# A change to a kernel

A Trainium2 kernel in Tile. Each change is traced through the code before it is run; then its result is given, and at the end why.

## The inputs

The reference program's inputs, by name, type and shape:

~~~text
x: float32 [8, 256, 512]
fside_S2_0: float32 [256]
ctx_2048: float32 [8, 256, 512]
mask_BxSx4224_bf0: bool [8, 256, 1056]
L0_attn_Wq: float32 [512, 512]
L0_attn_Wk: float32 [128, 512]
L0_attn_Wv: float32 [128, 512]
L0_attn_Wo: float32 [512, 512]
L0_attn_lambda_q1: float32 [16]
L0_attn_lambda_k1: float32 [16]
L0_attn_lambda_q2: float32 [16]
L0_attn_lambda_k2: float32 [16]
L0_attn_ln_w: float32 [32]
L0_xattn_k: float32 [32, 512]
L0_ffn_gate_up_proj: float32 [8, 704, 512]
L0_ffn_down_proj: float32 [8, 512, 352]
L0_ffn_router_w: float32 [8, 512]
L1_attn_w_qkv: float32 [1536, 512]
L1_attn_w_o: float32 [512, 512]
L1_xattn_wq: float32 [512, 512]
L1_xattn_wk: float32 [512, 512]
L1_xattn_wv: float32 [512, 512]
L1_xattn_wo: float32 [512, 512]
L1_ffn_W_gate: float32 [16, 512]
L1_ffn_W_qkv: float32 [1536, 512]
~~~

## The kernel

This version passes the check below. Parts that the changes do not touch are left out, as marked.

~~~python
import math
from bisect import insort
from contextlib import ExitStack
import concourse.bass as bass
import concourse.tile as tile
from concourse import mybir
from concourse._compat import with_exitstack
from concourse.masks import make_identity
F32 = mybir.dt.float32
BF16 = mybir.dt.bfloat16
AF = mybir.ActivationFunctionType
ALU = mybir.AluOpType
AX = mybir.AxisListType
PSUM = bass.MemoryType.PSUM
P = 128
B, S, D = 8, 256, 512
NT = B * S // P
TPG = 4
NG = NT // TPG
GT = TPG * P
KB = D // P
EPS = 1e-5
FAR = 1.0e30
# ... lines 24 to 34 left out
PH = NT // 2
NE = (PH * 2 * P - E * (P - 1) - 1) // P + 1
VB = 64
NV = (NT - TPG) * P // VB + H1
@with_exitstack
def decoder_kernel(ctx: ExitStack, tc: tile.TileContext, a: dict, out: bass.AP):
# ... lines 41 to 46 left out
    def x_tiles(pool):
        return [pool.tile([P, D], F32, tag=f"x{t}", name=f"x{t}") for t in range(NT)]
    rt = ctx.enter_context(tc.tile_pool(name="m_rt", bufs=1))
# ... lines 50 to 68 left out
    xd = dram.tile([NT, P, D], F32, tag="xd", name="xd")
# ... lines 70 to 99 left out
    def load_w(slot, at, src, cols, behind=None):
# ... lines 101 to 185 left out
    def turned_group(work, pools, g, bufs=1):
# ... lines 187 to 192 left out
    def add_norm_later(work, t, ps, at):
        r = work.tile([P, D], F32, tag="row", name="res", bufs=3)
        nc.vector.tensor_tensor(r, ps, x[t], ALU.add)
        at(1, "mid", norm_later(x[t], r, lambda f: at(0, "end", f)))
# ... lines 197 to 209 left out
    def diff_attention():
# ... lines 211 to 232 left out
        load_x(range(TPG, NT))
# ... lines 234 to 266 left out
        def prepare(work, pools, g, at, here):
# ... lines 268 to 301 left out
                need = turns[:2] + [(0, keys(batches[0]))]
                need += [(3, steps) for _, steps in turns[2:]]
                need += [(8, keys(batches[1])), (9, values_steps)]
            for b, tokens in enumerate(batches):
                for c, first in enumerate((0, 1, 4, 5)):
                    block = feature_block(pools, qT, xT, wq, 0, c, HD0**-0.5, tokens)
                    need.append((8 * b + first, block))
            need.sort(key=lambda piece: piece[0])
            if g == NG - 1:
                for t in range(2):
                    load_context(work, t)
                for t in range(NT):
                    slot = 16 * g + 6 + t
                    at(slot - here, "fill", [(TR, lambda t=t: turn_context(work, pools, t))])
            return (
                need,
                lambda rows, c, at, n: qT[rows, c // 4 * 2 + c % 2, at : at + n],
                lambda rows, c, at, n: kz[rows, c // 2 % 2, at : at + n],
                lambda k, h: v[:, k, 32 * (h % 4) : 32 * (h % 4) + 32],
            )
        cx = {}
        def load_context(work, t):
            cx[t] = work.tile([P, D], F32, tag="cx", name="cx")
            nc.sync.dma_start(out=cx[t], in_=cin[:, t, :])
        def turn_context(work, pools, t):
            c = work.tile([P, KB, P], F32, tag="cT", name="cT")
            turned(pools, c, cx.pop(t))
            nc.sync.dma_start(out=ctx_d[:, :, t * P : (t + 1) * P], in_=c)
            if t + 2 < NT:
                load_context(work, t + 2)
        def gather(work, pools, at, yT, n, c, o, r):
            k = c // 2 % 2 * 2 + c // 4
            y = yT[:, k, :]
            if c % 2 == 0:
                nc.vector.tensor_tensor(y, o, r, ALU.mult)
                return
            d = work.tile([P, S], F32, tag="second", name="second")
            nc.vector.scalar_tensor_tensor(d, o, nlam, r, ALU.mult, ALU.mult)
            nc.gpsimd.tensor_tensor(y, y, d, ALU.add)
            if n < B - 1:
                return
            sq = squares(n)[:, k, :]
            def sums():
                ps = pools.tile([P, 2, 4], F32, tag="mm", name="ps_ss")
                for i in range(2):
                    nc.tensor.matmul(
                        ps[:, i, :], lhsT=sq[:, i * P : (i + 1) * P], rhs=quad, start=True, stop=True
                    )
                rr = small.tile([P, 2 * 4], F32, tag="rr", name="rr")
                nc.vector.tensor_scalar(
                    rr, ps.rearrange("p i t -> p (i t)"), 1.0 / 32, EPS, ALU.mult, ALU.add
                )
                wide = work.tile([P, 2 * 4, 32], F32, tag="wide2", name="wide2")
                at(0, "end", lambda: nc.gpsimd.tensor_tensor(rr, rr, neg_half[:, :8], ALU.pow))
                at(1, "mid", lambda: nc.scalar.copy(wide, rr.unsqueeze(2).broadcast_to([P, 8, 32])))
                at(1, "fill", [(TR / 2, lambda: scale(wide))])
            def scale(wide):
                pt = pools.tile([P, 2, P], F32, tag="mm", name="pt_rr")
                for i in range(2):
                    nc.tensor.transpose(
                        pt[:, i, :], wide[:, 4 * i : 4 * i + 4, :].rearrange("p t d -> p (t d)"), ident
                    )
                nc.vector.tensor_tensor(y, y, pt.rearrange("p i q -> p (i q)"), ALU.mult)
                if k == 1:
                    last.extend(out_tile(work, pools, 2 * n + i, yT, at) for i in range(2))
                    for steps in last:
                        at(0, "fill", steps[: KB - 1])
                elif k == KB - 1:
                    for steps in last:
                        at(0, "fill", steps[KB - 1 :])
            at(1, "mid", lambda: nc.scalar.activation(sq, y, AF.Square))
            at(1, "fill", [(0.4, sums)])
        last = []
        def squares(n):
            n = n % 2 * KB * S
            return w[:, n : n + KB * S].rearrange("p (k s) -> p k s", k=KB)
        def out_tile(work, pools, t, yT, at):
            return out_block(pools, yT, t % 2, wo, lambda ps: add_norm_later(work, t, ps, at))
        def finish(work, pools, t0, yT, at):
            cost = 2 * (0.4 + TR + KB * MM)
# ... lines 382 to 387 stand in the diff
            nc.vector.tensor_copy(
                quads.rearrange("p (r t) -> p r t", r=8), quad.unsqueeze(1).broadcast_to([P, 8, 4])
            )
            means = work.tile([P, S], F32, tag="means", name="means", bufs=1)
            def sums():
                ps = pools.tile([P, S], F32, tag="mm", name="ps_ss")
                for k in range(KB):
                    nc.tensor.matmul(
                        ps[32 * k : 32 * k + 32, :],
                        lhsT=quads,
                        rhs=sq[:, k, :],
                        start=True,
                        stop=True,
                    )
                nc.vector.tensor_scalar(means, ps, 1.0 / 32, EPS, ALU.mult, ALU.add)
                at(0, "end", norms)
            def norms():
                pt = pools.tile([P, 2, P], F32, tag="mm", name="pt_ss")
                for i in range(2):
                    nc.tensor.transpose(pt[:, i, :], means[:, i * P : (i + 1) * P], ident)
                rr = work.tile([P, 2, H0], F32, tag="rrs", name="rr")
                nc.vector.tensor_copy(
                    rr.rearrange("p i (k t) -> p i k t", k=KB),
                    pt.rearrange("p i (k r t) -> p i k r t", k=KB, t=4)[:, :, :, 0],
                )
                roots(0, rr[:, 0, :])
                at(apart, "end", lambda: roots(1, rr[:, 1, :]))
            def roots(i, rr):
                def widen():
                    wide[i] = work.tile([P, H0, 32], F32, tag="wide", name="wide")
                    nc.scalar.copy(wide[i], rr.unsqueeze(2).broadcast_to([P, H0, 32]))
                def root(half):
                    r = rr[:, 8 * half : 8 * half + 8]
                    nc.gpsimd.tensor_tensor(r, r, neg_half[:, :8], ALU.pow)
                root(0)
                at(apart - 1, "end", lambda: root(1)) if apart > 1 else root(1)
                at(apart, "end", widen)
                at(apart + 1, "fill", [(TR, lambda: scaled(i))])
            def scaled(i):
                pt = pools.tile([P, KB, P], F32, tag="mm", name="pt_rr")
                for k in range(KB):
                    nc.tensor.transpose(
                        pt[:, k, :],
                        wide[i][:, 4 * k : 4 * k + 4, :].rearrange("p t d -> p (t d)"),
                        ident,
                    )
# ... lines 434 to 441 stand in the diff
    def long_conv(router, load_experts, xh, ch, ps_t, meanwhile):
        skip = a["fside_S2_0"]
        with ExitStack() as st:
            work = st.enter_context(
                tc.tile_pool(name="c_work", bufs=2, side="right", reuse_waits="tile")
            )
            psum = st.enter_context(tc.tile_pool(name="c_ps", bufs=6, space=PSUM))
            sk = work.tile([P, S], F32, tag="skip", name="skip", bufs=1)
            nc.sync.dma_start(out=sk, in_=skip.unsqueeze(0).broadcast_to([P, S]))
            tokens = ctx_d.rearrange("p k (b i s) -> p k b i s", b=B, i=2)
            for i in range(2):
                for k in range(KB):
                    nc.sync.dma_start(out=ch[i][:, k], in_=tokens[:, k, :, i, :])
            def turn(t):
                transpose(ps_t, xh[t % 2][:, :, t // 2, :], x[t])
            for t in range(0, NT, 2):
                turn(t)
            route = router(work)
            shape = [P, B, NHEAD, NHEAD]
            for h in range(NH):
                i, at = divmod(h * NHEAD, P)
                hs = slice(at, at + NHEAD)
                xv, cv = xh[i], ch[i]
                wt = work.tile([P, D], F32, tag="wt", name="wt", bufs=3)
                nc.sync.dma_start(out=wt, in_=toeplitz(h))
                if h == 2:
                    load_experts()
                kv = work.tile([P, KB, B, NHEAD, NHEAD], F32, tag="kv", name="kv")
                for k in range(KB):
                    (nc.gpsimd if k == KB - 1 else nc.vector).tensor_tensor(
                        kv[:, k],
                        xv[:, k, :, hs].unsqueeze(2).broadcast_to(shape),
                        cv[:, k, :, hs].unsqueeze(3).broadcast_to(shape),
                        ALU.mult,
                    )
                u = work.tile([P, KB, B, NHEAD], F32, tag="u", name="u")
                nc.gpsimd.tensor_tensor(u, xv[:, :, :, hs], cv[:, :, :, hs], ALU.mult)
                nc.gpsimd.tensor_tensor(
                    u,
                    u,
                    sk[:, h * NHEAD : (h + 1) * NHEAD].unsqueeze(1).unsqueeze(1).broadcast_to([P, KB, B, NHEAD]),
                    ALU.mult,
                )
                us = work.tile([P, KB, B], F32, tag="us", name="us")
                nc.vector.tensor_reduce(us, u, AX.X, ALU.add)
                r = work.tile([P, KB, B, NHEAD], F32, tag="r", name="r")
                nc.gpsimd.tensor_tensor(
                    r,
                    cv[:, :, :, hs],
                    us.unsqueeze(3).broadcast_to([P, KB, B, NHEAD]),
                    ALU.mult,
                )
                nc.gpsimd.tensor_tensor(r, r, xv[:, :, :, hs], ALU.add)
                yc = work.tile([P, KB, B, NHEAD], F32, tag="yc", name="yc")
                for lb in range(KB):
                    ps = psum.tile([P, B, NHEAD, NHEAD], F32, tag="y", name="ps_y")
                    project(
                        ps,
                        lambda k: wt[:, (lb - k) * P : (lb - k + 1) * P],
                        lambda k: kv[:, k],
                        n=lb + 1,
                    )
                    z = work.tile([P, B, NHEAD, NHEAD], F32, tag="z", name="z", bufs=3)
                    nc.vector.tensor_tensor(
                        z, ps, cv[:, lb, :, hs].unsqueeze(2).broadcast_to(shape), ALU.mult
                    )
                    nc.vector.tensor_reduce(yc[:, lb], z, AX.X, ALU.add)
                nc.gpsimd.tensor_tensor(xv[:, :, :, hs], r, yc, ALU.add)
                if h < 2:
                    for t in range(h * PH + 1, (h + 1) * PH, 2):
                        turn(t)
                    if h == 1:
                        x_first.close()
                if h == NH // 2 - 1:
                    tiles, choose, send, table = route(ps_t, xv, i)
                    for f in tiles:
                        f(work)
                    for f in (choose, send, table, meanwhile):
                        f()
            return route(ps_t, xh[1], 1)
# ... lines 522 to 528 left out
        at = pool.tile([P, m], F32, tag="fm_at", name="fm_at")
# ... lines 530 to 556 left out
    def experts(rt):
# ... lines 558 to 581 left out
        before = rt.tile([P, P], F32, tag="before", name="before")
# ... lines 583 to 585 left out
        v12 = rt.tile([P, 2, NT], F32, tag="v12", name="v12")
        slots = rt.tile([P, 2, NT], mybir.dt.int32, tag="slots", name="slots")
# ... lines 588 to 607 left out
        def router(work, rows_late):
# ... lines 609 to 613 left out
            nc.gpsimd.affine_select(
# ... lines 615 to 617 left out
                fill=0.0,
# ... lines 619 to 631 left out
            def route(ps_t, xv, half):
                tiles = list(range(half, NT, 2))
# ... lines 634 to 645 left out
                v1 = v12[:, 0, half:NT:2]
                v2 = v12[:, 1, half:NT:2]
# ... lines 648 to 709 left out
                def send():
# ... lines 711 to 717 left out
                    for j, oj in enumerate((o1, o2)):
# ... lines 719 to 721 left out
                        nc.vector.tensor_copy(slots[:, j, half:NT:2], sj)
# ... lines 723 to 750 left out
        def block_table(ps_t, counts, half):
# ... lines 752 to 756 left out
            full = rt.tile([P, NT], F32, tag="full", name="full")
            blk = rt.tile([P, NB], F32, tag="blk", name="blk")
# ... lines 759 to 770 left out
            c = rt.tile([P, E, NT], F32, tag="c_n", name="c_n")
            shape = [P, E, NT]
# ... lines 773 to 782 left out
            end = t8("end")
            nc.vector.tensor_copy(end[:, 0:1], nb[:, 0:1])
            for e in range(1, E):
                nc.vector.tensor_tensor(
                    end[:, e : e + 1], end[:, e - 1 : e], nb[:, e : e + 1], ALU.add
                )
            first = t8("first")
            nc.vector.tensor_tensor(first, end, nb, ALU.subtract)
# ... lines 791 to 795 left out
            nc.vector.tensor_tensor(c, end.unsqueeze(1).broadcast_to(shape), bb, ALU.is_le)
# ... lines 797 to 804 left out
            if half == 1:
                tables["count"] = rt.tile([P, 1], mybir.dt.int32, tag="i_count", name="i_count")
                nc.vector.tensor_copy(tables["count"], end[:, E - 1 : E])
# ... lines 808 to 827 left out
            nc.vector.tensor_scalar(row, row, float(NT), float(P), ALU.min, ALU.mult)
# ... lines 829 to 1018 left out
    def causal_attention(name, prepare, finish, upb=KB, gather=None):
# ... lines 1020 to 1025 left out
        with ExitStack() as st:
# ... lines 1027 to 1040 left out
            for i in range(2):
                neg.append(work.tile([P, 3, 4, upb], F32, tag=f"neg{i}", name="neg", bufs=1))
# ... lines 1043 to 1045 left out
            take = work.tile([P, upb], BF16, tag="take", name="take", bufs=1)
            with nc.allow_low_precision("zeros and ones"):
                nc.vector.tensor_reduce(
                    take, pick[:, : 3 * upb].rearrange("p (t c) -> p c t", t=3), AX.X, ALU.add
                )
            groups, negT, pT, yT = {}, {}, {}, {}
            def unit(u):
                return u // upb // 2, u // upb % 2, u % upb
            def maxima(u):
# ... lines 1055 to 1071 left out
                nc.gpsimd.affine_select(
# ... lines 1073 to 1075 left out
                    fill=-FAR,
# ... lines 1077 to 1080 left out
                return lambda: nc.vector.tensor_reduce(
                    neg[u // upb % 2][:, :, :, c], d, AX.X, ALU.max, negate=True
                )
            def split(n):
                rest = neg[n % 2]
                nc.vector.tensor_tensor(rest[:, 1], rest[:, 1], rest[:, 2], ALU.min)
                rest = rest[:, 0:2]
                for i in range(3):
                    t = terms[n % 2][:, :, :, i * upb : (i + 1) * upb]
                    nc.vector.tensor_copy(t, rest)
                    if i < 2:
                        less = work.tile([P, 2, 4, upb], F32, tag="less", name="less")
                        nc.vector.tensor_tensor(less, rest, t, ALU.subtract)
                        rest = less
            def turn(n):
                ps = pools.tile([P, 2, P], F32, tag="mm", name="ps_n")
                for i in range(2):
                    for s in range(4):
                        nc.tensor.matmul(
                            ps[32 * s : 32 * s + 32, i, :],
                            lhsT=terms[n % 2][:, i, s, :],
                            rhs=ident_b,
                            start=True,
                            stop=True,
                        )
                negT[n] = work.tile([P, S], BF16, tag="negT", name="negT")
                nc.scalar.copy(negT[n], ps.rearrange("p i c -> p (i c)"))
            def weights(u):
                g, b, c = unit(u)
                q, k, _ = groups[g]
                ps = ps_sc.tile([P, 4, D], F32, tag="sc", name="ps_k")
                block = ps[:, :, : 3 * P].rearrange("p s (j q) -> p s j q", j=3)
                for j in range(2):
                    at = 1 if j else slice(0, 3, 2)
                    for s in range(4):
                        rows = slice(32 * s, 32 * s + 32)
                        nc.tensor.matmul(
                            block[:, s, at, :],
                            lhsT=k(rows, c, b * S + j * P, P),
                            rhs=q(rows, c, b * S + j * P, P * (2 - j)),
                            start=True,
                            stop=False,
                        )
                    for s in range(4):
                        rows = slice(32 * s, 32 * s + 32)
                        nc.tensor.matmul(
                            block[:, s, at, :],
                            lhsT=take[rows, c : c + 1].broadcast_to([32, P]),
                            rhs=negT[u // upb][rows, j * P :],
                            start=False,
                            stop=True,
                        )
                p = pT[u] = work.tile([P, 4, 4, P], F32, tag="pT", name="pT")
                nc.scalar.activation(p[:, 0:3].rearrange("p j s q -> p s j q"), block, AF.Exp)
                nc.gpsimd.affine_select(
                    out=p[:, 0:2].rearrange("p j s q -> p (j s) q"),
                    in_=p[:, 0:2].rearrange("p j s q -> p (j s) q"),
                    compare_op=ALU.is_ge,
                    fill=0.0,
                    base=0,
                    pattern=[[0, 8], [1, P]],
                    channel_multiplier=-1,
                )
                if u < units - upb:
                    nc.gpsimd.tensor_tensor(p[:, 3], p[:, 1], p[:, 2], ALU.add)
            def products(u):
                g, b, c = unit(u)
                v = groups[g][2]
                p = pT.pop(u)
                late = u >= units - upb
                spare = late and u % 2
                ps = (pools if spare else ps_pv).tile(
                    [P, 2, S], F32, tag="mm" if spare else "pv", name="ps_pv"
                )
                for j in range(2):
                    for s in range(4):
                        nc.tensor.matmul(
                            ps[32 * s : 32 * s + 32, 0, j * P :],
                            lhsT=v(2 * b + j, 4 * c + s),
                            rhs=p[:, 1, s, :] if j else p[:, 0:3:2, s, :],
                            start=(j == 0),
                            stop=(j == 1),
                        )
                def divided():
                    first = p[:, 0:3:2] if late else p[:, 0:4:3]
                    for j in range(2 if late else 1):
                        for s in range(4):
                            nc.tensor.matmul(
                                ps[32 * s : 32 * s + 32, 1, j * P :],
                                lhsT=ones_v,
                                rhs=p[:, 1, s, :] if j else first[:, :, s, :],
                                start=(j == 0),
                                stop=(j == 1 or not late),
                            )
# ... lines 1175 to 1181 stand in the diff
                        nc.vector.tensor_tensor(yT[u // upb][:, c, :], ps[:, 0, :], r, ALU.mult)
                return divided
            upg = 2 * upb
            units = upg * NG
            wait = upb + 1
            lag = wait + 1
            now = [0]
            events = {}
            queue, after, current = [], [], []
            due = [0]
            def at(slots, place, f):
                if place == "due mid":
                    at(slots, "mid", lambda: insort(queue, f, key=lambda piece: piece[0]))
                elif place == "fill":
                    after.append((now[0] + slots, f))
                    after.sort(key=lambda piece: piece[0])
                else:
                    events.setdefault((now[0] + slots, place), []).append(f)
            def happen(place):
                for f in events.pop((now[0], place), []):
                    f()
            def fill(budget):
                while budget > 0.3:
                    if not current:
                        if after and after[0][0] <= now[0]:
                            due[0] = units + 99
                            current.extend(after.pop(0)[1])
                        elif queue:
                            due[0], steps = queue.pop(0)
                            current.extend(steps)
                        else:
                            return 0.0
                    c, f = current.pop(0)
                    f()
                    budget -= c
                return budget
            def begin(g):
                pieces, *groups[g] = prepare(work, pools, g, at, now[0])
                queue.extend((upg * g + slot, steps) for slot, steps in pieces)
                queue.sort(key=lambda piece: piece[0])
            def need(slot):
                spent = 0.0
                while (current and due[0] <= slot) or (queue and queue[0][0] <= slot):
                    while current:
                        c, f = current.pop(0)
                        f()
                        spent += c
                    if queue and queue[0][0] <= slot:
                        due[0], steps = queue.pop(0)
                        current.extend(steps)
                return spent
            def pressure(u):
                total = most = 0.0
                begun = [(due[0], current)] if current and due[0] < units + 99 else []
                for slot, steps in begun + queue:
                    total += sum(c for c, _ in steps)
                    most = max(most, total / max(1, slot - u))
                return most
            def sums(u):
                if not lag <= u < units + lag:
                    return lambda: None
                divided = products(u - lag)
                def rest():
                    nonlocal per_batch
                    divided()
                    if (u - lag) % upb == upb - 1:
                        n = (u - lag) // upb
                        per_batch = finish(work, pools, 2 * n, yT.pop(n), at)
                return rest
            begin(0)
            need(0)
            if name == "r":
                start.close()
                st.enter_context(tc.manual_schedule(engines=engines))
            per_batch = 0.0
            left = 0.0
            for u in range(units + lag + 2):
                now[0] = u
                happen("start")
                rate = max(2.4, pressure(u) + per_batch / upb)
                if u < units:
                    largest = maxima(u)
                    short = max(0.0, min(0.8, rate - 1.8))
                    if rate > 2.7:
# ... lines 1266 to 1275 stand in the diff
                    if u and u % upb == 0:
                        turn(u // upb - 1)
                    left = fill(left + MM)
                    largest()
                    if u % upb == upb - 1:
                        split(u // upb)
                else:
                    if u < units + wait:
                        weights(u - wait)
                    sums(u)()
                    happen("mid")
                    left = fill(left + rate) - need(u + 1)
                    if u == units:
                        turn(B - 1)
                happen("end")
            while after or current or events:
                now[0] += 1
                happen("start")
                happen("mid")
                fill(9.0)
                happen("end")
    def feature_block(pools, r, xT, w, at, c, scale=1.0, tokens=slice(0, GT)):
        cs = slice(at + c * P, at + (c + 1) * P)
        n = tokens.stop - tokens.start
        return product_steps(
            lambda: pools.tile([P, n], F32, tag="mm", name="ps_f"),
            lambda k: w[:, k, cs],
            lambda k: xT[0][:, k, tokens],
            lambda ps: nc.scalar.mul(r[:, c, tokens], ps, scale),
            MM * n / GT,
        )
    def token_block(pools, xT, w, at, ti, done, wide=False):
        return product_steps(
            lambda: pools.tile([P, D], F32, tag="mm", name="ps_t"),
            lambda k: xT[0][:, k, ti * P : (ti + 1) * P],
            lambda k: w[:, k, at : at + D],
            done,
            wide=wide,
        )
    def out_block(pools, yT, i, w, done):
        return product_steps(
            lambda: pools.tile([P, D], F32, tag="mm", name="ps_o"),
            lambda k: yT[:, k, i * P : (i + 1) * P],
            lambda k: w[:, k, :],
            done,
        )
    def self_weights(w, behind):
        return load_w(w, 0, a["L1_attn_w_qkv"], 3 * D, behind), load_w(
            w, 3 * D * KB, a["L1_attn_w_o"], D, behind
        )
    def self_attention(wqkv, wo, arrive):
        with tc.manual_schedule(engines={mybir.EngineType.DVE, mybir.EngineType.Pool}):
            first = [arrive(t) for t in range(2)]
            for load, _, _ in first:
                load()
            roots = []
            for _, add, _ in first:
                add(roots.append)
            for root, (_, _, norm) in zip(roots, first):
                root()
                norm()
        def prepare(work, pools, g, at, here):
            qT = work.tile([P, KB, GT], F32, tag="qT", name="qT")
            kT = work.tile([P, KB, GT], F32, tag="kT", name="kT")
            v = work.tile([P, TPG, D], F32, tag="v", name="v_s")
            xT, turns = turned_batches(work, pools, g)
            def arriving(t, slot, place):
                load, add, norm = arrive(t)
                at(slot - here, place, load)
                at(slot - here + 1, "mid", lambda: add(lambda f: at(0, "end", f)))
                at(slot - here + 2, "mid", norm)
            def value(ti, slot):
                return slot, token_block(
                    pools, xT, wqkv, 2 * D, ti, lambda ps: nc.scalar.copy(v[:, ti, :], ps)
                )
            hold = {(0, 1): 2, (1, 0): 5, (1, 1): 6}
            need = []
            for b in range(2):
                tokens = slice(b * S, (b + 1) * S)
                pieces = [(b * KB - (2 if g else 1), steps) for _, steps in turns[2 * b : 2 * b + 2]]
# ... lines 1356 to 1365 left out
                if g == 0 and b == 1:
                    for t in range(2, TPG):
                        arriving(t, 0, ("start", "end")[t % 2])
                if (g, b) in hold:
                    for slot, steps in pieces:
                        at(hold[g, b] - here, "due mid", (2 * KB * g + slot, steps))
# ... lines 1372 to 1374 left out
            if g + 1 < NG:
                for ti in range(TPG):
                    arriving((g + 1) * TPG + ti, 1 + ti if g == 0 else 2 * KB * g - 1 + ti, "end")
# ... lines 1378 to 1383 left out
        def finish(work, pools, t0, yT, at):
            for i in range(2):
                done = lambda ps, t=t0 + i: add_norm_later(work, t, ps, at)
                at(1, "fill", out_block(pools, yT, i, wo, done))
# ... lines 1388 to 1396 left out
    def seven_weights(work, w, eng):
        (a11, a12), (a21, a22) = quadrants(w)
        sums = [work.tile([P, 2, S], F32, tag="ws", name="ws", bufs=9) for _ in range(3)]
        eng.tensor_tensor(sums[0], a21, a22, ALU.add)
        eng.tensor_tensor(sums[1], sums[0], a11, ALU.subtract)
        eng.tensor_tensor(sums[2], a12, sums[1], ALU.subtract)
        eng.tensor_tensor(a21, a11, a21, ALU.subtract)
        return a11, a12, sums[1], a21, a22, sums[0], sums[2]
# ... lines 1405 to 1412 left out
    def seven_products(work, pools, weights, tokens, dst, token_major=False):
# ... lines 1414 to 1437 left out
    def cross_attention(wq, wk, wv, wo):
        scale = D**-0.5
        def batch(work, pools, ps_s, n, qT, kT, v, cx, ctxT):
# ... lines 1441 to 1455 left out
            def products():
# ... lines 1457 to 1459 left out
                yT.append(work.tile([P, KB, S], F32, tag="yT", name="yT_x", bufs=1))
                for f in range(0, KB, 2):
                    po = pools.tile([P, 2, S], F32, tag="pv", name="po_x", bufs=2)
# ... lines 1463 to 1469 left out
                    nc.scalar.copy(yT[0][:, f : f + 2, :], po)
            def out():
                for i in range(2):
                    ps = pools.tile([P, D], F32, tag="mm", name="ps_o")
                    project(
                        ps, lambda k: yT[0][:, k, i * P : (i + 1) * P], lambda k: wo[:, k, :]
# ... lines 1476 to 1480 left out
            yT = []
# ... lines 1482 to 1493 left out
                    cx = work.tile([P, 2, D], F32, tag="cx", name="cx_x")
# ... lines 1495 to 1527 left out
    def routed_attention(wqkv, wg):
        idx = index_row(const, H1, "idx_h")
        tiles = list(range(TPG, NT))
# ... lines 1531 to 1536 left out
        def gate_steps(work, pools):
            gate = work.tile([P, NT, H1], F32, tag="sel", name="gate")
            ind = work.tile([P, NT, H1], F32, tag="ind", name="ind", bufs=1)
            top = work.tile([P, NT], F32, tag="top", name="top", bufs=1)
# ... lines 1541 to 1560 left out
        def sending(work, pools, at):
            shape = [P, m, H1]
            o = gated["ind"][:, TPG:, :]
            slot = work.tile([P, m], mybir.dt.int32, tag="slot", name="slot", bufs=1)
# ... lines 1565 to 1568 left out
            def add_up():
# ... lines 1570 to 1580 left out
                sums.append(src)
                nc.vector.tensor_tensor(count, src[:, m - 1, :], o[:, m - 1, :], ALU.add)
            sums = []
            def place():
# ... lines 1585 to 1588 left out
                nc.tensor.matmul(ps[:, :m], lhsT=ones, rhs=sums[0], start=False, stop=True)
                most = m * P // VB
                full = work.tile([P, most], F32, tag="full", name="full", bufs=1)
                blk = work.tile([P, NV], F32, tag="blk", name="blk", bufs=1)
# ... lines 1593 to 1611 left out
                end, n = nb, 1
                while n < H1:
                    dst = work.tile([P, H1], F32, tag=f"end{n}", name="end_n", bufs=1)
                    nc.vector.tensor_copy(dst[:, :n], end[:, :n])
                    nc.vector.tensor_tensor(dst[:, n:], end[:, n:], end[:, : H1 - n], ALU.add)
                    end, n = dst, 2 * n
                nc.vector.tensor_tensor(nb, end, nb, ALU.subtract)
# ... lines 1619 to 1629 left out
                c = work.tile(by, F32, tag="yT", name="c_b")
                nc.vector.tensor_tensor(
                    c,
                    end.unsqueeze(1).broadcast_to(by),
# ... lines 1634 to 1721 left out
        def prepare(work, pools, g, at, here):
# ... lines 1723 to 1749 left out
            if g == 0:
# ... lines 1751 to 1763 left out
                rest = query(3)
# ... lines 1765 to 1771 left out
                early += rest[:2] + places + rest[2:] + loads[:4]
# ... lines 1773 to 1797 left out
            else:
# ... lines 1799 to 1810 left out
                def spread():
# ... lines 1812 to 1821 left out
                    at(0, "fill", [(TR, keys_turned)])
                for ti in range(TPG):
                    if g == 1:
                        slot, place = first + ti // 2, ("end", "mid")[ti // 2]
                    else:
                        slot, place = first + (ti + 1) // 2, ("end", "mid")[ti % 2]
                    at(slot - here, place, lambda ti=ti: fetch(ti))
                at(8 * g - 1 - here, "mid", spread)
# ... lines 1830 to 1837 left out
        def finish(work, pools, t0, yT, at):
            def out(i):
                t = t0 + i
                ps = pools.tile([P, KB, P], F32, tag="mm", name="ps_y")
                for k in range(KB):
                    nc.tensor.transpose(ps[:, k, :], yT[:, k, i * P : (i + 1) * P], ident)
                add_norm_later(work, t, ps.rearrange("p k d -> p (k d)"), at)
                at(1, "mid", lambda: nc.sync.dma_start(out=xout[:, t, :], in_=x[t]))
            for i in range(2):
                at(1, "fill", [(TR, lambda i=i: out(i))])
# ... lines 1848 to 1851 left out
    with ExitStack() as st_self:
# ... lines 1853 to 1889 left out
        def arrive(t):
            load, add, norm = combine(t, w_x)
            def last():
                norm()
                if t == NT - 1:
# ... lines 1895 to 1949 left out
~~~

## The check

Each version is built for the chip and then run in the instruction-level simulator with its race detector on. The run must end, and the outputs must be finite and agree with the reference within bounds. A version can fail by a data race, a semaphore race, a deadlock, NaN or inf, wrong values, a read of memory that it has not written, or a refusal by the build. The simulator fills memory that was never written with NaN and refuses most reads of bytes that still belong to an earlier tile. Tile gives a tile its slot at its first write; tiles of one tag take their slots in the order in which the code first writes them, while other ready work may be reordered; a deadlock over slots is found when the kernel is built.

## Change 1, to the kernel above

~~~diff
--- before.py
+++ after.py
@@ -382,6 +382,7 @@
             if t0 == NT - 2:
                 return cost
             apart = 1 if t0 == NT - 4 else 2
+            hurry = t0 == NT - 4
             wide = {}
             sq = squares(t0 // 2)
             quads = work.tile([P, 32], F32, tag="quads", name="quads", bufs=1)
@@ -434,8 +435,8 @@
                 y = yT[:, :, i * P : (i + 1) * P]
                 nc.vector.tensor_tensor(y, y, pt, ALU.mult)
                 at(1, "fill", out_tile(work, pools, t0 + i, yT, at))
-            at(1, "start", lambda: nc.scalar.activation(sq, yT, AF.Square))
-            at(1, "fill", [(0.7, sums)])
+            at(1, "start" if hurry else "end", lambda: nc.scalar.activation(sq, yT, AF.Square))
+            at(1 if hurry else 2, "fill", [(0.7, sums)])
             return cost
         causal_attention("a", prepare, finish, 8, gather)
         st0.close()
@@ -1175,7 +1176,9 @@
                     r = work.tile([P, S], F32, tag="rsum", name="rsum")
                     nc.vector.reciprocal(r, ps[:, 1, :])
                     if c == 0:
-                        yT[u // upb] = work.tile([P, KB, S], F32, tag="yT", name="yT_b")
+                        yT[u // upb] = work.tile(
+                            [P, KB, S], F32, tag="yT", name="yT_b", bufs=3 if name == "a" else 2
+                        )
                     if gather:
                         gather(work, pools, at, yT[u // upb], u // upb, c, ps[:, 0, :], r)
                     else:
@@ -1266,10 +1269,14 @@
                         short += (rate - 2.7) / 2
                     left = fill(left + short)
                     rest = sums(u)
-                    happen("mid")
+                    if name != "a":
+                        rest()
+                        happen("mid")
                     if u >= wait:
                         weights(u - wait)
-                    rest()
+                    if name == "a":
+                        rest()
+                        happen("mid")
                     if u % upg == upb and u // upg + 1 < NG:
                         begin(u // upg + 1)
                     left = fill(left + rate - short - MM) - need(u + 1)
~~~

### Trace

1. The diff, hunk by hunk.
 - Hunk 1 adds the Python flag `hurry`, true only for `t0 == NT - 4`. With NT = 16 that is t0 = 12, batch 6.
 - Hunk 2 alters when `sq` (a part of `w`) is written by ScalarE, and when `sums` runs. For batches 0 to 5 the square moves from place "start" to "end" of slot +1, and `sums` moves from fill +1 to fill +2. Among the tags it touches are `mm`, `means`, `rrs`, `wide` and `yT`.
 - Hunk 3 gives tag `yT` three buffers for name "a" and two otherwise. The tile is 4 x 256 x 4 = 4096 bytes per partition.
 - Hunk 4 is in the branch `u < units`. For names other than "a" the order becomes products, `rest()`, "mid", weights. For "a" it becomes products, weights, `rest()`, "mid". Before, it was products, "mid", weights, `rest()`. Tags `sc`, `pv`, `pT`, `rsum`, `yT` are touched by order only.

2. Slots for "a": upb = 8, so upg = 16, NG = 4, units = 64, wait = 9, lag = 10. Batch n ends with unit 8n + 7, whose `rest` runs at slot u0 = 8n + 17. So u0 is 17 for n = 0, 57 for n = 5, 65 for n = 6 and 73 for n = 7.

3. Hunk 1: is `hurry` defined before use? The early return for `t0 == NT - 2` comes first, and the uses lie after the assignment in the same function. For batch 6, `"start"` and `1` reproduce the old timing.

4. Hunk 2, first trip: can `sums` run before the square has been issued? For n = 0, finish runs at slot 17. The square is put in events (18, "end") and the piece in `after` at 19. `fill` takes it only when `after[0][0] <= now[0]`, so at 19 or later, and `happen("end")` of 18 is by then past. For n = 5 the square is at 58 "end" and sums at 59. For n = 6 the square is at 66 "start", and the fill of 66 follows; slot 66 lies in the `else` branch, and `happen("start")` opens each slot. Closed by `happen("start")` before any `fill`, and by the +2.

5. Does the square still read the values of the right batch? `sq` and `yT` are closure values of this finish call. Between u0 and the end of u0 + 1, only the gather of the next batch at c = 0 runs, which writes its own `yT` tile. The writes `tensor_tensor(y, y, pt, ALU.mult)` in `scaled` come several slots later. The square therefore sees the unscaled products.

6. Does another batch overwrite `sq` before `sums` reads it? `n % 2 * KB * S` gives two halves of 1024 columns. Batch n + 2 squares at least 16 slots later, while sums is due 2 slots after u0. Batch 7 uses the half of batch 5: its first square follows its first odd c, unit 57 at slot 67, so it is issued at slot 68 "mid". Sums of 5 is due at 59. A piece that lagged would still be recorded as an earlier reader only if it came first. `after` is taken ahead of `queue` and sorted by slot, so nine slots of fill stand between. The other contents of `w` are loaded in unprinted lines; batches 6 and 7 keep the old timing and write the same two halves later than batch 5 does, so no later load into those halves can newly fall before a square.

7. Are single-buffer tiles kept alive across two batches?
 - `quads` is written in finish at u0, read at u0 + 2 and rewritten at u0 + 8.
 - `means` is written in `sums`, and `norms` reads it at "end" of the same slot.
 - `wide[0]` is written at "end" of u0 + 4 and read at fill u0 + 5. `wide[1]` is written at "end" of u0 + 6 and read at u0 + 7. For n = 5 that is 61, 62, 63, 64.
 - Batch 6 starts its sums at 66, so its `wide` comes later still.
 No wait runs from an earlier batch to a later one here.

8. Hunk 3: does the later finish need a longer-lived `yT`? `out_tile` for half 1 becomes due at u0 + 8 and may lag. Batch n + 1 takes its slot at u0 + 1, and batch n + 2 at u0 + 9. With two buffers the write for n + 2 would wait on those out projections; with three it takes a free slot, and batch n + 3 at u0 + 17 is the first to reuse. For n = 4, u0 = 49, reuse by batch 7 is at slot 66, against the last readers due at 57. The first-write order remains 0, 1, ..., 7, since c == 0 comes before the rest.

9. Hunk 3, other names: tag `yT` in the routed part is also used by `c = work.tile(by, F32, tag="yT", name="c_b")` without `bufs`. Could an explicit 2 disagree with the pool's number? The opening of `work` is left out. The old line also omitted `bufs`, so if the pool's number is 2 nothing changes. That number is not printed.

10. Space: three buffers add 4096 bytes per partition in "a" over a pool number of 2. The Trainium skill's SBUF page leaves about 208 KiB usable per partition. The total in this phase cannot be formed from the printed lines, so a refusal remains possible but is not shown.

11. Hunk 4, names other than "a": does `rest()` need anything from the "mid" or weights that now follow it? `divided` reads `p` of unit u - lag, which `weights` wrote at slot u - 1, because lag = wait + 1. `p[:, 3]` is added in the same call. `ones_v` is constant. The PSUM bank `ps` was begun in `products`, called just before. Its two groups use columns 0 to 255 and 256 to 511 of one bank.

12. Do the flags in that bank stay right? In `products`, j = 0 has `start=True` for each quadrant and j = 1 adds; all eight matmuls are issued before `divided` starts its own groups. The PSUM page says the first flag of a group clears the bits of the bank on that quadrant, not the data. The first groups are complete by then, so no partial sum is lost. In `divided`, for units that are not late, one matmul per quadrant has start and stop. TensorE's matmuls stay in that order in both orders of hunk 4.

13. With `rest()` ahead of weights, can an in-order engine lock? PE: products, divided, weights. Products and divided need Pool's output for unit u - lag, issued in the previous slot. Vector: reciprocal and multiply, then the mid work. Nothing in `rest()` waits on weights of this slot.

14. Do events go missing? An event put at the current slot's "mid" from `rest()` would now be seen rather than missed in this branch. The printed calls in `rest` use +1 (`at(1, "fill", ...)`, and in gather +1 "mid" for batch 7). An event put by the mid functions at `at(0, "end", f)` still meets `happen("end")` afterwards.

15. "a": does weights or `rest()` need what "mid" did first? Printed mid work is `add_norm_later`'s norm of `x[t]` from `r`, and gather's square and `wide` copy. The latter exist only for n = 7, so at slots from 67, in the unchanged `else` branch. Norm touches `x`, `res` and small tiles; weights reads q, k, `take` and `negT`; `rest` reads `p`, `ones_v`, `nlam`, `quad`, `yT`, tiles of its own and PSUM. No overlap. Mid work in `prepare`'s omitted lines is not visible.

16. Does the delayed norm break the three `row` tiles? `res` tiles are first written in `fill`, which before this slot's mid is only the `short` fill, as it was. No `row` tile is taken by weights or `rest()`.

17. `pT` in "a": `p` of unit u - lag is still read by `divided` after `weights(u - wait)` takes the next slot. Two tiles live, exactly as in the old order, and `pT.pop(u)` holds no other.

18. Weighing: no printed line yields a race, a stale read or a cycle. The riskiest new access is `sums` reading `sq` after the later square, closed by `at(1 if hurry else 2, "fill", ...)` against the "end" of slot +1. What remains is the extra 4 KiB of `yT` (a refusal), and mid work in unprinted lines of `prepare`. The forecast is a pass.

Verdict before the run: it passes the check (chance of passing: 82 in 100).

### Result

The version passed the check. It also gave the right result on a Trainium2 chip.

## Why change 1 passed

A near version deadlocked:

~~~text
DeadlockException: Deadlock detected!
Tile full_8275 (needed by I-8277, InstIota from kernel.py::761) is waiting for a slot of tag 'full' (without tag= or offset=, a tile's tag is its name) of pool 'm_rt' (bufs=1); all of that tag's slots are held by full_7081.
Tile blk_8276 (needed by I-8278, InstIota from kernel.py::761) is waiting for a slot of tag 'blk' (without tag= or offset=, a tile's tag is its name) of pool 'm_rt' (bufs=1); all of that tag's slots are held by blk_7082.
Tile yT_b_2806 (needed by I-2807, InstTensorTensor from kernel.py::336) is waiting for a slot of tag 'yT' of pool 'a_work' (bufs=2); all of that tag's slots are held by yT_b_1524, yT_b_2102.
[cut]
~~~

From that version to this one:

~~~diff
--- before.py
+++ after.py
@@ -1177,5 +1177,7 @@
                     nc.vector.reciprocal(r, ps[:, 1, :])
                     if c == 0:
-                        yT[u // upb] = work.tile([P, KB, S], F32, tag="yT", name="yT_b")
+                        yT[u // upb] = work.tile(
+                            [P, KB, S], F32, tag="yT", name="yT_b", bufs=3 if name == "a" else 2
+                        )
                     if gather:
                         gather(work, pools, at, yT[u // upb], u // upb, c, ps[:, 0, :], r)
~~~

The weak place is the life of `yT` in "a". Batch n finishes at slot u0 = 8n + 17. With `hurry` false, the square runs at the "end" of u0 + 1 and `sums` falls due at u0 + 2, one slot later than before. `scaled(1)` then falls due at u0 + 7 and its `out_tile` at u0 + 8. `fill` works to a budget, so those reads can spill further. Batch n + 2 first writes its tile at u0 + 9, in `rest()`, ahead of that slot's main `fill`.

The rule, from the message and the check: a tile takes its slot at its first write and waits while every slot of its tag is held. In the near version `yT_b_2806` waits in `a_work (bufs=2)`, its slots held by `yT_b_1524` and `yT_b_2102`; I-2807 is the `gather` multiply. Likely the oldest tile's remaining readers stand behind that write or need work that does; the cut message does not name them. The waits on `full` and `blk` are likely downstream.

`bufs=3 if name == "a" else 2` gives the write a free slot. Reuse then comes with batch n + 3 at u0 + 17, nine slots after the last piece falls due.

The trace in hindsight. The forecast was right, and step 8 decided it: two buffers make batch n + 2 wait on the out projections, three do not. It stopped at a wait and did not say the wait could close into a deadlock; step 18 then named `sums` reading `sq` as the riskiest access instead.

Step 6, "at least 16 slots later", is false: batch 5 squares at 58 and batch 7 at 68, 10 slots. Step 15, "so at slots from 67", is false: unit 57 is at slot 67, but its square is put at `at(1, "mid", ...)`, slot 68. Step 14, "The printed calls in `rest` use +1", is false too: in "a", `finish` puts `sums` at +2 while `hurry` is false. No printed call there names the current slot, so that step's conclusion stands.

The run settles step 10's space doubt, and the message gives the number of `a_work`, 2, which step 10 supposed. Step 9 asked about the pools of the other names, whose number stays unprinted. Steps 9, 10 and 15 rested partly on left-out lines.

To carry over. When a change delays the readers of a rotating tile, compare the slot where its last reader can be issued with the slot where the tile `bufs` batches later is first written. If the margin is about one slot and the readers run from a budgeted `fill`, check for a slot deadlock.
